# A change to a kernel

A Trainium2 kernel in raw Bass. Each change is traced through the code before it is run; then its result is given, and at the end why.

## The inputs

From the reference program:

~~~python
kernel_name = 'mk_vit_tower_cls_d2_tok_img1024_r4_f848ba'
~~~

The reference program's inputs, by name, type and shape:

~~~text
x: float32 [16, 3, 96, 96]
cls_tok: float32 [1, 1, 256]
L0_tok_W: float32 [256, 768]
L0_tok_b: float32 [256]
L0_tok_cls_token: float32 [1, 1, 256]
L0_tok_pos_embed: float32 [1, 37, 256]
L0_attn_Wq: float32 [256, 256]
L0_attn_Wk: float32 [256, 256]
L0_attn_Wv: float32 [256, 256]
L0_attn_Wo: float32 [256, 256]
L0_attn_lambda_q1: float32 [16]
L0_attn_lambda_k1: float32 [16]
L0_attn_lambda_q2: float32 [16]
L0_attn_lambda_k2: float32 [16]
L0_attn_ln_w: float32 [32]
L0_attn_ln_b: float32 [32]
L0_ffn_weight: float32 [256, 256]
L0_ffn_disha: float32 [64, 256]
L1_attn_q_proj: float32 [256, 256]
L1_attn_k_proj: float32 [256, 256]
L1_attn_v_proj: float32 [256, 256]
L1_attn_o_proj: float32 [256, 256]
L1_ffn_W_router: float32 [256, 4]
L1_ffn_W1: float32 [4, 256, 1024]
L1_ffn_b1: float32 [4, 1024]
L1_ffn_Wo: float32 [1024, 256]
L1_ffn_bo: float32 [256]
L1_ffn_ln_gamma: float32 [256]
L1_ffn_ln_beta: float32 [256]
~~~

## The kernel

This version passes the check below. Parts that the changes do not touch are left out, as marked.

~~~python
from contextlib import ExitStack
import math
import numpy as np
import concourse.bass as bass
from concourse import mybir
F32 = mybir.dt.float32
F32R = mybir.dt.float32r
BF16 = mybir.dt.bfloat16
ALU = mybir.AluOpType
ACT = mybir.ActivationFunctionType
AX = mybir.AxisListType.X
P = 128
B, CIN, IMG, PATCH = 16, 3, 96, 16
NP = IMG // PATCH
PD = CIN * PATCH * PATCH
S = NP * NP + 2
E = 256
EC = E // P
PC = PD // P
G = 2
GB = B // G
TT = 102
GT = 3
GN = GT * TT
NT = G * GT
N = G * GN
H0, D0 = 8, 16
H1, D1 = 16, 16
HC = H1 // EC
KT = 3
KC = -(-H1 // KT)
KR = KT * S
VW = D1 + 1
NX = 4
FF = 1024
FC = FF // P
PAIRS = B // 2
HALF = 64
LAMBDA_INIT = 0.8 - 0.6 * math.exp(-0.3 * 12)
RMS_EPS, LN_EPS, LN_EPS_OUT = 1e-8, 1e-5, 1e-12
SCALE0 = 1.0 / D0 ** 0.25
SCALE1 = 1.0 / D1 ** 0.5
MASKED = -1e30
NORMS = 5
NV = 4
ROWS = 3 + NP * NP + 1
CONSTS = {"lam": 4 * D0, "lnwb": 2, "hmask": HC, "vmask": KT * D1, "causal": S, "rowsel": P, "ident": P}
ROUTE_FROM = PAIRS // G - 1
EARLY_CHUNKS = 2
TOK_LOADS = 3
WARM_UP = 9
PAIR_EARLY = {NT: 0, NT + 1: 1}
KEYS_EARLY = {(NT - 1, 0): (0, (0, 1, 2)), (NT - 1, 1): (0, (3, 4, 5)), (NT - 1, 2): (0, (6, 7)),
              (NT - 1, 3): (1, (0, 1, 2)), (NT - 1, 4): (1, (3, 4, 5, 6, 7))}
QK_LATE = {0: (2, 3), 1: (0,), 2: (1,)}
def routes(slot):
    at = [2 * (t + t // GT) for t in range(NT)]
    return [(t, slot - at[t]) for t in reversed(range(NT)) if 0 <= slot - at[t] < 4]
def slot_of(p, half):
    return 2 * (p - ROUTE_FROM) + half
def pairs_of(t):
    return (t // GT) * (PAIRS // G) + -(-min((t % GT + 1) * TT, GB * S) // (2 * S))
def tower_kernel(nc, patches, tok_w, rows_sel, const, wqkv, rope, w0, wq1, wk1, wv1, wo1, vones, wr, w1, b1,
                 low, wo2, tail, out):
    with ExitStack() as ctx:
        def sb(name, shape, dt=F32):
            return ctx.enter_context(nc.sbuf_tensor(name, shape, dt))
        def sem(name):
            return ctx.enter_context(nc.semaphore(name))
        bank = [ctx.enter_context(nc.psum_tensor(f"bank{i}", [P, 512], F32)) for i in range(8)]
        const_sb = sb("const_sb", [P, sum(CONSTS.values())])
        part, at = {}, 0
        for name, width in CONSTS.items():
            part[name] = const_sb[:, at:at + width]
            at += width
        lam_sb = part["lam"].rearrange("p (a b d) -> p a b d", a=2, b=2)
        lnwb_sb, hmask_sb, ident = part["lnwb"], part["hmask"], part["ident"]
        vmask_sb = part["vmask"][0:KR].rearrange("p (j e) -> p j e", j=KT)
        causal_f, rowsel_f = part["causal"][0:S], part["rowsel"][0:S]
        wq1_sb = sb("wq1_sb", [P, EC, E])
        wk1_sb = sb("wk1_sb", [P, EC, E])
        wv1_sb = sb("wv1_sb", [P, EC, E])
        wo1_sb = sb("wo1_sb", [P, EC, E])
        causal_sb = sb("causal_sb", [S, S], BF16)
        rowsel_sb = sb("rowsel_sb", [S, P], BF16)
        identb = sb("identb", [P, P], BF16)
        wr_sb = sb("wr_sb", [P, EC, NX])
        w1_sb = sb("w1_sb", [P, EC, NX, FF])
        b1_sb = sb("b1_sb", [2 * NX, FF])
        b1_parts = sb("b1_parts", [2 * NX, FF], F32R)
        low_sb = sb("low_sb", [2 * NX, 2])
        wo2_sb = sb("wo2_sb", [P, FC, E])
        tail_sb = sb("tail_sb", [P, 3 * E + NX])
        bo_sb = tail_sb[:, 0:E]
        gamma_sb = tail_sb[:, E:2 * E]
        beta_sb = tail_sb[:, 2 * E:3 * E]
        tie_sb = tail_sb[:, 3 * E:3 * E + NX]
        expo = sb("expo", [P, 16])
        h = sb("h", [P, NT, E])
        xn = sb("xn", [P, NT, E])
        x1T = sb("x1T", [P, EC, N])
        qT = sb("qT", [P, G, EC, GN])
        aT1 = sb("aT1", [P, EC, N])
        x3T = sb("x3T", [P, EC, N])
        stats = sb("stats", [P, NORMS, NT, 6])
        mean = sb("mean", [P, NORMS, NT, 2])
        vare = sb("vare", [P, NORMS, NT, 1])
        rstd = sb("rstd", [P, NORMS, NT, 1])
        lam_p = sb("lam_p", [P, 2, D0])
        lam_e = sb("lam_e", [P, 2])
        neg_lam = sb("neg_lam", [P, 1])
        lnwb_s = sb("lnwb_s", [P, 2])
        pool_b = sb("pool_b", [P, FC * N])
        hT = pool_b[:, :].rearrange("p (c n) -> p c n", c=FC)
        patches_sb = pool_b[:, 0:PC * N].rearrange("p (t c n) -> p t c n", t=NT, c=PC)
        ms = sb("ms", [P, 2, 2, H0])
        x3 = sb("x3", [P, 2, 2, EC, KT, S])
        vb = sb("vb", [KR, 2, KC, 2, KT, VW])
        prob = sb("prob", [P, 2, EC, HC, S])
        smx = sb("smx", [P, 2, EC, HC])
        pT = sb("pT", [KR, 2, KC, P])
        oc = sb("oc", [P, 2, H1, VW])
        orc = sb("orc", [P, H1])
        on = sb("on", [P, 2, E])
        lmax = sb("lmax", [P, 1])
        lcand = sb("lcand", [P, NX])
        oh = sb("oh", [P, 2, 2, NX], BF16)
        ohT = sb("ohT", [2 * NX, N], F32R)
        early = ExitStack()
        def sb_early(name, shape, dt=F32):
            return early.enter_context(nc.sbuf_tensor(name, shape, dt))
# ... lines 132 to 158 left out
        early.close()
        xm_hi = sb("xm_hi", [P, EC, NX, N], F32R)
        xm_lo = sb("xm_lo", [P, EC, NX, N], F32R)
        w_hi = sb("w_hi", [P, 2, EC * NX, P], F32R)
        w_lo = sb("w_lo", [P, 2, EC * NX, P], F32R)
        x3_hi = sb("x3_hi", [P, 2, EC, TT], F32R)
        x3_lo = sb("x3_lo", [P, 2, EC, TT])
# ... lines 166 to 204 left out
        pv_done, pv_copied, on_ready = sem("pv_done"), sem("pv_copied"), sem("on_ready")
        ot_done, ot_copied = sem("ot_done"), sem("ot_copied")
        logit_done, oh_ready, ohb_done = sem("logit_done"), sem("oh_ready"), sem("ohb_done")
        xm_ready, ohT_copied = sem("xm_ready"), sem("ohT_copied")
        w_hi_ready, w_lo_ready, b1_ready = sem("w_hi_ready"), sem("w_lo_ready"), sem("b1_ready")
        x3_split = sem("x3_split")
        ff_done, ff_ready, y_done = sem("ff_done"), sem("ff_ready"), sem("y_done")
        xbo_ready, hb_ready, yo_ready, y_taken = sem("xbo_ready"), sem("hb_ready"), sem("yo_ready"), sem("y_taken")
        def tile_cols(t):
            return slice(t * TT, (t + 1) * TT)
        def pair_cols(p, i):
            b = 2 * p + i
            at = (b // GB) * GN + (b % GB) * S
            return slice(at, at + S)
        block = ctx.enter_context(nc.Block())
        @block.sync
        def _(sp):
# ... lines 222 to 234 left out
            for dst, src in ((wq1_sb, wq1), (wk1_sb, wk1), (wv1_sb, wv1), (wo1_sb, wo1), (vb, vones),
                             (wr_sb, wr), (b1_sb, b1), (low_sb, low)):
                sp.dma_start(dst[:], src).then_inc(d_l1, 16)
            sp.dma_start(w1_sb[:], w1).then_inc(d_w1, 16)
            sp.dma_start(wo2_sb[:], wo2).then_inc(d_w1, 16)
            sp.dma_start(tail_sb[:], tail).then_inc(d_tail, 16)
            for t in range(NT):
                sp.wait_ge(yo_ready, t + 1)
                sp.dma_start(out[tile_cols(t), :], yo[0:TT, t % 2, :]).then_inc(d_out[t % 2], 16)
            sp.wait_ge(d_out[0], 16 * (NT // 2))
            sp.wait_ge(d_out[1], 16 * (NT // 2))
        @block.tensor
        def _(pe):
            mm = nc.tensor.matmul
            def turn(k, t, src, psum, rows_=TT):
                for c in range(EC):
                    last = nc.tensor.transpose(psum[:, c * P:c * P + rows_], src[0:rows_, c * P:(c + 1) * P],
                                               ident[0:rows_, 0:rows_])
                last.then_inc(turned[k], 1)
            def keep_warm(n):
                for _ in range(n):
                    mm(bank[7][:, :], still[:, 0:P], still[:, :], start=True, stop=True)
            def project(t, chunks):
                if chunks[0] == 0:
# ... lines 259 to 261 left out
                for c in chunks:
                    if t == 0 and c % (PC // TOK_LOADS) == 0:
                        pe.wait_ge(d_tok[c * TOK_LOADS // PC], 16)
                    mm(bank[2][0:TT, 0:E], patches_sb[:, t, c, :], tok_w_sb[:, c, :], start=(c == 0), stop=False)
                if chunks[-1] == PC - 1:
                    if t == 0:
                        pe.wait_ge(d_rows, 16)
                    mm(bank[2][0:TT, 0:E], sel_sb[:, tile_cols(t)], rows_sb[:, :],
                       start=False, stop=True).then_inc(proj_done, 1)
            def to_qkv(t):
# ... lines 272 to 278 left out
                for c in range(EC):
                    if t == 0:
                        pe.wait_ge(d_qkv[c], 16)
                    last = mm(bank[0][0:TT, :], xT0[:, c, :], wqkv_sb[:, c, 0:2 * E],
                              start=(c == 0), stop=(c == EC - 1))
                last.then_inc(qkv_done, 1)
                for c in range(EC):
                    last = mm(bank[1][0:TT, 0:E], xT0[:, c, :], wqkv_sb[:, c, 2 * E:3 * E],
                              start=(c == 0), stop=(c == EC - 1))
                last.then_inc(qkv_done, 1)
            def to_wo(t):
# ... lines 290 to 299 left out
                for c in range(EC):
                    last = mm(bank[3][0:TT, 0:E], aT[:, c, :], wo0_sb[:, c, :], start=(c == 0), stop=(c == EC - 1))
                last.then_inc(wo_done, 1)
            def to_ffn(t):
                pe.wait_ge(xn_ready[1], t + 1)
                turn(2, t, xn[:, t, :], bank[5])
                if t + 3 < NT:
                    project(t + 3, range(0, 2))
                pe.wait_ge(copied[2], t + 1)
                pe.wait_ge(wo_added, t + 1)
                for c in range(EC):
                    last = mm(bank[3][0:TT, 0:E], xTf[:, c, :], wf_sb[:, c, :], start=(c == 0), stop=(c == EC - 1))
                last.then_inc(ffn_done, 1)
            def to_second(t):
                pe.wait_ge(xn_ready[2], t + 1)
                if t:
                    pe.wait_ge(copied[3], t)
                turn(3, t, xn[:, t, :], bank[6])
            def qk_unit(g, i, o):
                w, c_out = (wq1_sb, i) if i < EC else (wk1_sb, i - EC)
                if g and i == EC:
                    pe.wait_ge(copied[3], NT)
                if g and i < EC:
                    pe.wait_ge(qk1_copied, 2 * EC + i + 1)
                for c in range(EC):
                    last = mm(o[:, 0:GN], w[:, c, c_out * P:(c_out + 1) * P],
                              x1T[:, c, g * GN:(g + 1) * GN], start=(c == 0), stop=(c == EC - 1))
                last.then_inc(qk1_done, 1)
            def values(p):
                pe.wait_ge(x3_ready, p + 1)
                if p:
                    pe.wait_ge(v1_copied, p)
                for i in range(2):
                    for c in range(EC):
                        last = mm(bank[7][0:KR, i * E:(i + 1) * E],
                                  x3[:, p % 2, i, c, :, :].rearrange("p j k -> p (j k)"), wv1_sb[:, c, :],
                                  start=(c == 0), stop=(c == EC - 1))
                last.then_inc(v1_done, 1)
            def scores(p):
                g = 2 * p // GB
                pe.wait_ge(qk1_copied, 2 * EC * (g + 1))
                if p:
                    pe.wait_ge(s1_sub, p)
                for c in range(EC):
                    o = bank[c][:, 0:HC * S]
                    mm(o, rowsel_sb[:, :], causal_sb[:, :].unsqueeze(1).to_broadcast([S, HC, S]),
                       start=True, stop=False, skip_group_check=True)
                    for i in range(2):
                        b = (2 * p + i) % GB
                        last = mm(bank[c][HALF * i:HALF * i + S, 0:HC * S], qT[:, g, c, b * S:(b + 1) * S],
                                  km[g][:, c, b, :, :], start=False, stop=(i == 1), skip_group_check=True)
                last.then_inc(s1_done, 1)
            def turn_probs(p):
                pe.wait_ge(p1_ready, p + 1)
                if p:
                    pe.wait_ge(pv_copied, p)
                else:
                    pe.wait_ge(ffn_added, NT)
                pf = prob[:, p % 2, :, :, :].rearrange("p c h k -> p (c h k)")
                for c in range(KC):
                    r = KR if c < KC - 1 else S
                    last = nc.tensor.transpose(bank[2 + c // 4][0:r, (c % 4) * P:(c % 4 + 1) * P],
                                               pf[:, c * KR:c * KR + r], ident[:, :])
                last.then_inc(pt_done, 1)
            def mix_values(p):
                pe.wait_ge(pt_copied_a, p + 1)
                pe.wait_ge(pt_copied_v, p + 1)
                pe.wait_ge(v1_copied, p + 1)
                for c in range(KC):
                    r, w = (KR, KT * VW) if c < KC - 1 else (S, VW)
                    at = (c % 4) * 2 * KT * VW
                    o = bank[2 + c // 4][0:HALF + S, at:at + 2 * KT * VW].rearrange("p (i w) -> p i w", i=2)
                    last = mm(o[:, :, 0:w], pT[0:r, p % 2, c, 0:HALF + S],
                              vb[0:r, p % 2, c, :, :, :].rearrange("p i j w -> p i (j w)")[:, :, 0:w],
                              start=True, stop=True)
                last.then_inc(pv_done, 1)
            def turn_mixed(p):
                pe.wait_ge(on_ready, p + 1)
                if p:
                    pe.wait_ge(ot_copied, p)
                for c in range(EC):
                    last = nc.tensor.transpose(bank[4][:, c * P:(c + 1) * P], on[:, p % 2, c * P:(c + 1) * P],
                                               ident[:, :])
                last.then_inc(ot_done, 1)
            def route(t, step_):
                if step_ == 0:
                    pe.wait_ge(ot_copied, pairs_of(t))
                    if t == 0:
                        pe.wait_ge(qk1_copied, 2 * EC * G)
                    if t:
                        pe.wait_ge(copied[4], t)
                    for c in range(EC):
                        last = mm(bank[5][0:TT, 0:E], aT1[:, c, tile_cols(t)], wo1_sb[:, c, :],
                                  start=(c == 0), stop=(c == EC - 1))
                    last.then_inc(wo1_done, 1)
                elif step_ == 1:
                    pe.wait_ge(xn_ready[3], t + 1)
                    turn(4, t, xn[:, t, :], bank[5])
                elif step_ == 2:
                    pe.wait_ge(copied[4], t + 1)
                    if t:
                        pe.wait_ge(xm_ready, t)
                        pe.wait_ge(ohT_copied, t)
                    for c in range(EC):
                        last = mm(bank[6][0:TT, 0:NX], x3T[:, c, tile_cols(t)], wr_sb[:, c, :],
                                  start=(c == 0), stop=(c == EC - 1))
                    last.then_inc(logit_done, 1)
                else:
                    pe.wait_ge(oh_ready, t + 1)
                    for e in range(NX):
                        mm(bank[6][:, e * TT:(e + 1) * TT], oh[0:TT, t % 2, 0, e:e + 1].to_broadcast([TT, P]),
                           identb[0:TT, 0:TT], start=True, stop=True)
                    mm(bank[6][0:2 * NX, NX * TT:NX * TT + TT],
                       oh[0:TT, t % 2, :, :].rearrange("p a x -> p (a x)"), identb[0:TT, 0:TT],
                       start=True, stop=True).then_inc(ohb_done, 1)
            pe.wait_ge(still_ready, 1)
            keep_warm(WARM_UP)
            project(0, range(PC))
            keep_warm(WARM_UP)
            pe.wait_ge(d_const, 16)
            for t in range(-1, NT + 2):
                if t in PAIR_EARLY:
                    scores(PAIR_EARLY[t])
                    values(PAIR_EARLY[t])
                if 1 <= t <= NT:
                    to_wo(t - 1)
                if t >= 2:
                    to_second(t - 2)
                if t == NT - 1:
                    pe.wait_ge(qkv_copied, 2 * NT)
                    qk_unit(0, EC + 1, bank[4])
                    qk_unit(0, 1, bank[0])
                if t + 1 < NT:
                    to_qkv(t + 1)
                if t == -1:
                    project(1, range(PC))
                if 1 <= t <= NT:
                    to_ffn(t - 1)
                if 2 <= t + 2 < NT:
                    project(t + 2, range(2 if t else 0, PC))
                if t == NT - 2:
                    pe.wait_ge(d_l1, 16 * 8)
                    pe.wait_ge(copied[3], GT)
                    qk_unit(0, EC, bank[7])
                    qk_unit(0, 0, bank[2])
            def experts(g, f):
                n = g * FC + f
                cols = slice(g * GN, (g + 1) * GN)
                if f == 0:
                    pe.wait_ge(xm_ready, GT * (g + 1))
                    pe.wait_ge(ohT_copied, GT * (g + 1))
                if n >= 2:
                    pe.wait_ge(ff_ready, n - 1)
                if n == 0:
                    pe.wait_ge(b1_ready, 1)
                o = bank[n % 2][:, 0:GN]
                mm(o, b1_parts[:, f * P:(f + 1) * P], ohT[:, cols], start=True, stop=False)
                for w, x in ((w_hi, xm_hi), (w_hi, xm_lo), (w_lo, xm_hi)):
                    if w is w_hi:
                        pe.wait_ge(w_hi_ready, n + 1)
                    else:
                        pe.wait_ge(w_lo_ready, n + 1)
                    for e in range(NX):
                        for c in range(EC):
                            last = mm(o, w[:, n % 2, c * NX + e, :], x[:, c, e, cols], start=False,
                                      stop=(w is w_lo and e == NX - 1 and c == EC - 1))
                last.then_inc(ff_done, 1)
            def down(t):
                pe.wait_ge(ff_ready, FC * (t // GT + 1))
                if t >= 2:
                    pe.wait_ge(y_taken, t - 1)
                for f in range(FC):
                    last = mm(bank[2 + t % 2][0:TT, 0:E], hT[:, f, tile_cols(t)], wo2_sb[:, f, :],
                              start=(f == 0), stop=(f == FC - 1))
                last.then_inc(y_done, 1)
            for p in range(PAIRS):
                ahead = 1 <= p < PAIRS - 1
                if ahead:
                    scores(p + 1)
                for t, step_ in routes(slot_of(p - 1, 1)):
                    route(t, step_)
                turn_probs(p)
# ... lines 482 to 485 left out
                if p:
                    turn_mixed(p - 1)
                for t, step_ in routes(slot_of(p, 0)):
                    route(t, step_)
                if p == PAIRS - 1:
                    pe.wait_ge(d_w1, 32)
                    experts(0, 0)
                mix_values(p)
            experts(0, 1)
            for t, step_ in routes(slot_of(PAIRS - 1, 1)):
                route(t, step_)
            turn_mixed(PAIRS - 1)
            for t, step_ in routes(slot_of(PAIRS, 0)):
                route(t, step_)
            for f in range(EARLY_CHUNKS, FC):
                experts(0, f)
                for t, step_ in routes(slot_of(PAIRS, 0) + f - EARLY_CHUNKS + 1):
                    route(t, step_)
            for f in range(FC):
                experts(1, f)
                if f % 2 and f // 2 < GT:
                    down(f // 2)
            for t in range(GT, NT):
                down(t)
        @block.scalar
        def _(act):
            fn = nc.scalar.activation
            def turn_out(k, t, psum, dst, **affine):
                act.wait_ge(turned[k], t + 1)
                fn(dst, psum[:, 0:EC * P].rearrange("p (c n) -> p c n", c=EC)[:, :, 0:TT],
                   ACT.Identity if affine else ACT.Copy, **affine).then_inc(copied[k], 1)
            def h_copy(t):
                act.wait_ge(proj_done, t + 1)
                fn(h[0:TT, t, :], bank[2][0:TT, 0:E], ACT.Copy).then_inc(h_ready, 1)
            def squares(t):
                act.wait_ge(att_ready, t + 1)
                fn(attsq[0:TT, :], att[0:TT, :], ACT.Square).then_inc(sq_ready, 1)
            def qkv_out(t):
                act.wait_ge(qkv_done, 2 * t + 1)
                if t >= 1:
                    act.wait_ge(rope_ready, t)
                if t >= 2:
                    act.wait_ge(prodv_ready, t - 1)
                    act.wait_ge(att_ready, t - 1)
                fn(qk[0:TT, :], bank[0][0:TT, :], ACT.Copy).then_inc(qkv_copied, 1)
                if t:
                    squares(t - 1)
                act.wait_ge(qkv_done, 2 * t + 2)
                fn(v0[0:TT, t % 2, :], bank[1][0:TT, 0:E], ACT.Copy).then_inc(qkv_copied, 1)
            def exps(t):
                act.wait_ge(s0_ready, t + 1)
                fn(s0[0:TT], s0[0:TT], ACT.Exp, scale=SCALE0).then_inc(p0_ready, 1)
            def queries_out(g, c, psum, n):
                act.wait_ge(qk1_done, n)
                fn(qT[:, g, c, :], psum[:, 0:GN], ACT.Copy).then_inc(qk1_copied, 1)
            def keys_out(g, c, psum, n, heads=range(HC)):
                act.wait_ge(qk1_done, n)
                src = psum[:, 0:GB * S].rearrange("p (b k) -> p b k", b=GB)
                for j in heads:
                    last = fn(km[g][:, c, :, j, :], src, ACT.Copy, scale=hmask_sb[:, j:j + 1])
                if HC - 1 in heads:
                    last.then_inc(qk1_copied, 1)
            def keys_early(t, place):
                if (t, place) in KEYS_EARLY:
                    c, heads = KEYS_EARLY[t, place]
                    keys_out(0, c, bank[(7, 4)[c]], (1, 3)[c], heads)
            def probs(p):
                act.wait_ge(s1_sub, p + 1)
                x = prob[:, p % 2, :, :, :]
                fn(x, x, ACT.Exp, scale=SCALE1).then_inc(p1_ready, 1)
            def probs_out(p):
                act.wait_ge(pt_done, p + 1)
                if p >= 2:
                    act.wait_ge(pv_done, p - 1)
                fn(pT[:, p % 2, 0:4, :], bank[2][0:KR, :].rearrange("p (c n) -> p c n", c=4),
                   ACT.Copy).then_inc(pt_copied_a, 1)
# ... lines 562 to 575 left out
            def mixed_turned(p):
                act.wait_ge(ot_done, p + 1)
                at = pair_cols(p, 0).start
                fn(aT1[:, :, at:at + 2 * S].rearrange("p c (i n) -> p c i n", i=2),
                   bank[4][:, 0:EC * P].rearrange("p (c i n) -> p c i n", c=EC, i=2)[:, :, :, 0:S],
                   ACT.Copy).then_inc(ot_copied, 1)
            def route(t, step_):
                if step_ == 1:
                    turn_out(4, t, bank[5], x3T[:, :, tile_cols(t)])
                elif step_ == 3:
                    act.wait_ge(ohb_done, t + 1)
                    fn(ohT[:, tile_cols(t)], bank[6][0:2 * NX, NX * TT:NX * TT + TT], ACT.Copy).then_inc(ohT_copied, 1)
            def weights_up(n):
                if n >= 2:
                    act.wait_ge(ff_done, n - 1)
                f = n % FC
                fn(w_hi[:, n % 2, :, :], w1_sb[:, :, :, f * P:(f + 1) * P].rearrange("p c x n -> p (c x) n"),
                   ACT.Copy).then_inc(w_hi_ready, 1)
# ... lines 594 to 596 left out
            for t in range(-1, NT + 2):
# ... lines 598 to 605 left out
                if t >= 2:
                    turn_out(3, t - 2, bank[6], x1T[:, :, tile_cols(t - 2)])
                keys_early(t, 2)
                if t in PAIR_EARLY:
# ... lines 610 to 627 left out
            def experts(g, f):
                n = g * FC + f
                act.wait_ge(ff_done, n + 1)
                fn(hT[:, f, g * GN:(g + 1) * GN], bank[n % 2][:, 0:GN], ACT.Gelu).then_inc(ff_ready, 1)
            for p in range(PAIRS):
                for t, step_ in routes(slot_of(p - 1, 1)):
                    route(t, step_)
                probs_out(p)
                if 1 <= p < PAIRS - 1:
                    probs(p + 1)
                if p < EC:
                    keys_out(1, p, bank[5 + p], 2 * EC + p + 1, range(HC // 2))
                if p:
                    mixed_turned(p - 1)
                for t, step_ in routes(slot_of(p, 0)):
                    route(t, step_)
                if p == PAIRS - 1:
                    weights_up(1)
                    experts(0, 0)
                mixed_out(p)
                if p < EC:
                    keys_out(1, p, bank[5 + p], 2 * EC + p + 1, range(HC // 2, HC))
                if p == PAIRS - 2:
                    act.wait_ge(d_w1, 32)
                    weights_up(0)
# ... lines 653 to 655 left out
            experts(0, 1)
            for t, step_ in routes(slot_of(PAIRS - 1, 1)):
                route(t, step_)
            mixed_turned(PAIRS - 1)
            for t, step_ in routes(slot_of(PAIRS, 0)):
                route(t, step_)
            for f in range(EARLY_CHUNKS, FC):
                weights_up(f + 1)
                experts(0, f)
                for t, step_ in routes(slot_of(PAIRS, 0) + f - EARLY_CHUNKS + 1):
                    route(t, step_)
            for f in range(FC):
                if f + 1 < FC:
                    weights_up(FC + f + 1)
                experts(1, f)
        @block.vector
        def _(dve):
            tt, ts, red = nc.vector.tensor_tensor, nc.vector.tensor_scalar, nc.vector.tensor_reduce
            count = [0]
            r = slice(0, TT)
            def mark(ins):
                count[0] += 1
                ins.then_inc(s_v, 1)
                return count[0]
            def need(n):
                dve.wait_ge(s_v, n)
            def step(ins):
                need(mark(ins))
            def moments_1(k, t, src):
                return mark(nc.vector.bn_stats(stats[r, k, t, :], src))
            def moments_2(k, t, n):
                need(n)
                return mark(nc.vector.bn_aggr(mean[r, k, t, :], stats[r, k, t, :]))
            def moments_3(k, t, n, eps):
                need(n)
                ts(vare[r, k, t, :], mean[r, k, t, 1:2], eps, None, ALU.add).then_inc(var_ready[k], 1)
            def moments(k, t, src, eps):
                moments_3(k, t, moments_2(k, t, moments_1(k, t, src)), eps)
            def normed(k, t, src, dst):
                dve.wait_ge(rstd_ready[k], t + 1)
                ts(dst, src, mean[r, k, t, 0:1], rstd[r, k, t, :], ALU.subtract, ALU.mult).then_inc(xn_ready[k], 1)
            def prepare():
                dve.wait_ge(d_const, 16)
                step(tt(lam_p[:], lam_sb[:, :, 0, :], lam_sb[:, :, 1, :], ALU.mult))
                red(lam_e[:, :], lam_p[:], AX, ALU.add).then_inc(s_lam, 1)
                step(ts(lnwb_s[:, :], lnwb_sb[:, :], 1.0 - LAMBDA_INIT, None, ALU.mult))
                dve.wait_ge(s_lame, 1)
                step(tt(neg_lam[:], lam_e[:, 1:2], lam_e[:, 0:1], ALU.subtract))
                step(ts(neg_lam[:], neg_lam[:], -LAMBDA_INIT, None, ALU.add))
                nc.vector.memset(oc[:], 1.0).then_inc(dve_setup, 1)
            def halves(x):
                return x.rearrange("p (n a d) -> p n a d", n=H0, a=2)
            q, k_ = halves(qk_c[r, 0:E]), halves(qk_c[r, E:2 * E])
            av = att[r, :].rearrange("p (n e) -> p n e", n=H0)
            mx, sm, rc = (small[r, i] for i in range(3))
            def added(k, t, done, psum, gone):
                dve.wait_ge(done, t + 1)
                tt(h[r, t, :], h[r, t, :], psum[r, 0:E], ALU.add).then_inc(gone, 1)
                dve.wait_ge(gone, t + 1)
                moments(k, t, h[r, t, :], LN_EPS)
            def softmax_in(p):
                dve.wait_ge(s1_done, p + 1)
                if p >= 2:
                    dve.wait_ge(pt_done, p - 1)
                for c in range(EC):
                    sc = bank[c][:, 0:HC * S].rearrange("p (h k) -> p h k", h=HC)
                    m = smx[:, p % 2, c, :]
                    step(red(m, sc, AX, ALU.max))
                    last = tt(prob[:, p % 2, c], sc, m.unsqueeze(2).to_broadcast([P, HC, S]), ALU.subtract)
                last.then_inc(s1_sub, 1)
            def values(p):
                dve.wait_ge(v1_done, p + 1)
                if p >= 2:
                    dve.wait_ge(pv_done, p - 1)
                nf = KC - 1
                for i in range(2):
                    src = bank[7][0:KR, i * E:i * E + nf * KT * D1].rearrange("p (c j e) -> p c j e", c=nf, j=KT)
                    tt(vb[:, p % 2, 0:nf, i, :, 0:D1], src, vmask_sb[:, :, :].unsqueeze(1).to_broadcast([KR, nf, KT, D1]),
                       ALU.mult)
                    last = nc.vector.tensor_copy(vb[0:S, p % 2, nf, i, 0, 0:D1],
                                                 bank[7][0:S, i * E + nf * KT * D1:(i + 1) * E])
                last.then_inc(v1_copied, 1)
            def attend(t):
                here, before, after = 0 <= t < NT, 1 <= t <= NT, t + 1 < NT
                if here:
                    step(tt(prod[r, 0], q[:, :, 0, :].unsqueeze(2).to_broadcast([TT, H0, H0, D0]),
                            k_[:, :, 0, :].unsqueeze(1).to_broadcast([TT, H0, H0, D0]), ALU.mult))
                    summed = mark(red(s0[r, 0], prod[r, 0], AX, ALU.add))
                if t >= 2:
                    dve.wait_ge(ffn_done, t - 1)
# ... lines 746 to 757 left out
                if here:
                    dve.wait_ge(prod1_ready, t + 1)
                    second = mark(red(s0[r, 1], prod[r, 1], AX, ALU.add))
                if after:
                    m = moments_2(0, t + 1, m)
                if t >= 2:
                    m2 = moments_2(2, t - 2, m2)
                if here:
                    need(summed)
                    need(second)
                    top = mark(red(mx, s0[r], AX, ALU.max))
                if after:
                    moments_3(0, t + 1, m, LN_EPS)
# ... lines 771 to 780 left out
                    if t == NT:
                        dve.wait_ge(d_l1, 16 * 8)
                    softmax_in(PAIR_EARLY[t])
                    values(PAIR_EARLY[t])
                if here:
                    dve.wait_ge(p0_ready, t + 1)
                    dve.wait_ge(qkv_copied, 2 * t + 2)
                    step(red(sm, s0[r], AX, ALU.add))
                    step(nc.vector.reciprocal(rc, sm))
                    step(ts(rc[:, 1, :], rc[:, 1, :], neg_lam[r, :], None, ALU.mult))
                    step(tt(s0[r], s0[r], rc.unsqueeze(3).to_broadcast([TT, 2, H0, H0]), ALU.mult))
                    tt(amix[r], s0[r, 0], s0[r, 1], ALU.add).then_inc(amix_ready, 1)
                    dve.wait_ge(amix_ready, t + 1)
                    if before:
                        dve.wait_ge(attn_ready, t)
                    tt(prodv[r, 0:NV], amix[r, 0:NV].unsqueeze(2).to_broadcast([TT, NV, 2 * D0, H0]),
                       v0[r, t % 2, :].rearrange("p (m e) -> p e m", m=H0).unsqueeze(1)
                       .to_broadcast([TT, NV, 2 * D0, H0]), ALU.mult).then_inc(prodv_mine, 1)
                if before:
                    dve.wait_ge(wo_done, t)
                    tt(h[r, t - 1, :], h[r, t - 1, :], bank[3][r, 0:E], ALU.add).then_inc(wo_added, 1)
                if here:
                    dve.wait_ge(prodv_mine, t + 1)
                    red(av[:, 0:NV, :], prodv[r, 0:NV], AX, ALU.add)
                if before:
                    dve.wait_ge(wo_added, t)
                    moments(1, t - 1, h[r, t - 1, :], LN_EPS)
                if here:
                    dve.wait_ge(prodv_ready, t + 1)
                    red(av[:, NV:H0, :], prodv[r, NV:H0], AX, ALU.add).then_inc(att_ready, 1)
                if before:
                    normed(1, t - 1, h[r, t - 1, :], xn[r, t - 1, :])
                if after:
                    dve.wait_ge(qkv_copied, 2 * t + 3)
                    if t == -1:
                        dve.wait_ge(d_rope, 16)
                    cos = rope_sb[r, t + 1, 0, :].unsqueeze(1).to_broadcast([TT, 4 * H0, D0])
                    turned_c = mark(tt(qk_c[r, :].rearrange("p (g d) -> p g d", d=D0),
                                       qk[r, :].rearrange("p (g d) -> p g d", d=D0), cos, ALU.mult))
                if here:
                    dve.wait_ge(sq_ready, t + 1)
                    step(red(ms[r, t % 2, 0, :], attsq[r, :].rearrange("p (n e) -> p n e", n=H0), AX, ALU.add))
                    ts(ms[r, t % 2, 0, :], ms[r, t % 2, 0, :], 1.0 / (2 * D0), RMS_EPS,
                       ALU.mult, ALU.add).then_inc(ms_ready, 1)
                if after:
                    need(turned_c)
                    dve.wait_ge(rope_s_ready, t + 2)
                    tt(qk_c[r, :], qk_c[r, :], qk_s[r, :], ALU.add).then_inc(rope_ready, 1)
                if after:
                    dve.wait_ge(rope_ready, t + 2)
            def probs_out(p):
                dve.wait_ge(pt_done, p + 1)
                nc.vector.tensor_copy(pT[:, p % 2, 4, :], bank[3][0:KR, 0:P])
                nc.vector.tensor_copy(pT[0:S, p % 2, 5, :], bank[3][0:S, P:2 * P]).then_inc(pt_copied_v, 1)
            def mixed(p):
                dve.wait_ge(pv_copied, p + 1)
                if p >= 2:
                    dve.wait_ge(ot_done, p - 1)
                if p:
                    dve.wait_ge(on_ready, p)
                step(nc.vector.reciprocal(orc[:, :], oc[:, p % 2, :, D1]))
                tt(on[:, p % 2, :].rearrange("p (h e) -> p h e", h=H1), oc[:, p % 2, :, 0:D1],
                   orc[:, :].unsqueeze(2).to_broadcast([P, H1, D1]), ALU.mult).then_inc(on_ready, 1)
            def route(t, step_):
                if step_ == 0:
                    added(3, t, wo1_done, bank[5], wo1_added)
                elif step_ == 1:
                    normed(3, t, h[r, t, :], xn[r, t, :])
                elif step_ == 2:
                    dve.wait_ge(logit_done, t + 1)
                    step(red(lmax[r, :], bank[6][r, 0:NX], AX, ALU.max))
                    step(nc.vector.scalar_tensor_tensor(out=lcand[r, :], in0=bank[6][r, 0:NX], scalar=lmax[r, :],
                                                        in1=tie_sb[r, :], op0=ALU.is_equal, op1=ALU.mult))
                    step(red(lmax[r, :], lcand[r, :], AX, ALU.max))
                    ts(oh[r, t % 2, 0, :], lcand[r, :], lmax[r, :], None, ALU.is_equal)
                    ts(oh[r, t % 2, 1, :], lcand[r, :], lmax[r, :], None, ALU.is_equal).then_inc(oh_ready, 1)
                    dve.wait_ge(oh_ready, t + 1)
                else:
                    dve.wait_ge(ohT_copied, t + 1)
                    dve.wait_ge(x3_split, t + 1)
                    for x, src in ((xm_hi, x3_hi[:].bitcast(F32)), (xm_lo, x3_lo)):
                        for c in range(EC):
                            last = tt(x[:, c, :, tile_cols(t)],
                                      bank[6][:, 0:NX * TT].rearrange("p (x n) -> p x n", x=NX),
                                      src[:, t % 2, c, :].unsqueeze(1).to_broadcast([P, NX, TT]), ALU.mult)
                    last.then_inc(xm_ready, 1)
            def bias_parts():
                step(nc.vector.tensor_copy(b1_parts[:, :], b1_sb[:, :]))
                step(ts(b1_sb[:, :], b1_sb[:, :], low_sb[:, 0:1], None, ALU.mult))
                nc.vector.scalar_tensor_tensor(out=b1_parts[:, :], in0=b1_parts[:, :].bitcast(F32),
                                               scalar=low_sb[:, 1:2], in1=b1_sb[:, :],
                                               op0=ALU.mult, op1=ALU.add).then_inc(b1_ready, 1)
            def weights_low(n):
                dve.wait_ge(w_hi_ready, n + 1)
                f = n % FC
                tt(w_lo[:, n % 2, :, :], w1_sb[:, :, :, f * P:(f + 1) * P].rearrange("p c x n -> p (c x) n"),
                   w_hi[:, n % 2, :, :].bitcast(F32), ALU.subtract).then_inc(w_lo_ready, 1)
            nc.vector.memset(still[:, :], 0.0).then_inc(still_ready, 1)
            prepare()
            attend(-1)
            for t in range(NT + 2):
                attend(t)
            for p in range(PAIRS):
                ahead = 1 <= p < PAIRS - 1
                if ahead:
                    softmax_in(p + 1)
                if p == ROUTE_FROM:
                    dve.wait_ge(d_tail, 16)
                probs_out(p)
                for t, step_ in routes(slot_of(p - 1, 1)):
                    if step_ == 3:
                        route(t, step_)
                if ahead:
                    values(p + 1)
                elif p:
                    weights_low(0)
                for t, step_ in routes(slot_of(p, 0)):
                    route(t, step_)
                if p == PAIRS - 1:
                    weights_low(1)
                for t, step_ in routes(slot_of(p, 1)):
                    if step_ == 1:
                        route(t, step_)
                mixed(p)
                if p == 1:
                    bias_parts()
            weights_low(2)
            for t, step_ in routes(slot_of(PAIRS, 0)):
                route(t, step_)
            def finish(t):
                dve.wait_ge(y_done, t + 1)
                dve.wait_ge(xbo_ready, t + 1)
                tt(y[r, t % 2, :], bank[2 + t % 2][r, 0:E], xbo[r, t % 2, :], ALU.add).then_inc(y_taken, 1)
                dve.wait_ge(y_taken, t + 1)
                moments(4, t, y[r, t % 2, :], LN_EPS_OUT)
                normed(4, t, y[r, t % 2, :], y[r, t % 2, :])
                dve.wait_ge(xn_ready[4], t + 1)
                step(tt(y[r, t % 2, :], y[r, t % 2, :], gamma_sb[r, :], ALU.mult))
                dve.wait_ge(hb_ready, t + 1)
                if t >= 2:
                    dve.wait_ge(d_out[t % 2], 16 * (t // 2))
                tt(yo[r, t % 2, :], y[r, t % 2, :], hb[r, t % 2, :], ALU.add).then_inc(yo_ready, 1)
                dve.wait_ge(yo_ready, t + 1)
            for f in range(EARLY_CHUNKS, FC):
                weights_low(f + 1)
                for t, step_ in routes(slot_of(PAIRS, 0) + f - EARLY_CHUNKS + 1):
                    route(t, step_)
            for f in range(FC):
                if f + 1 < FC:
                    weights_low(FC + f + 1)
                if f % 2 == 0 and 2 <= f and f // 2 - 1 < GT:
                    finish(f // 2 - 1)
            for t in range(GT, NT):
                finish(t)
        @block.gpsimd
        def _(pool):
# ... lines 937 to 946 left out
            def power(k, t):
                pool.wait_ge(var_ready[k], t + 1)
                tt(rstd[r, k, t, :], vare[r, k, t, :], expo[r, 0:1], ALU.pow).then_inc(rstd_ready[k], 1)
            q = qk_c[r, 0:E].rearrange("p (n a d) -> p n a d", n=H0, a=2)
            k_ = qk_c[r, E:2 * E].rearrange("p (n a d) -> p n a d", n=H0, a=2)
            def products(t):
                pool.wait_ge(rope_ready, t + 1)
                tt(prod[r, 1], q[:, :, 1, :].unsqueeze(2).to_broadcast([TT, H0, H0, D0]),
                   k_[:, :, 1, :].unsqueeze(1).to_broadcast([TT, H0, H0, D0]), ALU.mult).then_inc(prod1_ready, 1)
            def value_products(t):
                pool.wait_ge(amix_ready, t + 1)
                nv = H0 - NV
                tt(prodv[r, NV:H0], amix[r, NV:H0].unsqueeze(2).to_broadcast([TT, nv, 2 * D0, H0]),
                   v0[r, t % 2, :].rearrange("p (m e) -> p e m", m=H0).unsqueeze(1).to_broadcast([TT, nv, 2 * D0, H0]),
                   ALU.mult).then_inc(prodv_ready, 1)
# ... lines 962 to 974 left out
            def rms_power(t):
                pool.wait_ge(ms_ready, t + 1)
                tt(ms[r, t % 2, 1, :], ms[r, t % 2, 0, :], expo[r, 0:H0], ALU.pow).then_inc(rms_ready, 1)
            def repeat(p):
                if p % (PAIRS // G) == 0:
                    pool.wait_ge(copied[3], GT * (2 * p // PAIRS + 1))
                if p >= 2:
                    pool.wait_ge(v1_done, p - 1)
                for i in range(2):
                    for c in range(EC):
                        last = nc.gpsimd.tensor_copy(
                            x3[:, p % 2, i, c],
                            x1T[:, c, pair_cols(p, i)].unsqueeze(1).to_broadcast([P, KT, S]))
                last.then_inc(x3_ready, 1)
            def route(t, step_):
                if step_ == 0:
                    power(3, t)
                elif step_ == 1:
                    pool.wait_ge(copied[4], t + 1)
                    if t >= 2:
                        pool.wait_ge(xm_ready, t - 1)
                    nc.gpsimd.tensor_copy(x3_hi[:, t % 2], x3T[:, :, tile_cols(t)]).then_inc(s_p, 1)
                    pool.wait_ge(s_p, t + 2)
                    tt(x3_lo[:, t % 2], x3T[:, :, tile_cols(t)], x3_hi[:, t % 2].bitcast(F32),
                       ALU.subtract).then_inc(x3_split, 1)
            for t in range(-1, NT + 2):
# ... lines 1001 to 1018 left out
                if t in (NT - 1, NT):
                    repeat(t - (NT - 1))
            for p in range(PAIRS):
                if p + 2 < PAIRS:
                    repeat(p + 2)
                for half in range(2):
                    for t, step_ in routes(slot_of(p, half)):
                        route(t, step_)
            pool.wait_ge(d_tail, 16)
            def residual(t):
                pool.wait_ge(xn_ready[3], t + 1)
                if t >= 2:
                    pool.wait_ge(yo_ready, t - 1)
                tt(xbo[r, t % 2, :], xn[r, t, :], bo_sb[r, :], ALU.add).then_inc(xbo_ready, 1)
                tt(hb[r, t % 2, :], h[r, t, :], beta_sb[r, :], ALU.add).then_inc(hb_ready, 1)
            for slot in range(slot_of(PAIRS, 0), 2 * (NT + 1)):
                for t, step_ in routes(slot):
                    route(t, step_)
            residual(0)
# ... lines 1038 to 1042 left out
def rope_tables():
    inv = (1.0 / np.float32(10000.0) ** (np.arange(0, D0, 2, dtype=np.float32) / np.float32(D0))).astype(np.float32)
    slot = np.arange(N) % GN
    pos = (slot % S).astype(np.float32)
    f = pos[:, None] * inv[None, :]
    cos, sin = np.cos(f), np.sin(f)
    t = np.stack([np.concatenate([cos, cos], 1), np.concatenate([-sin, sin], 1)], 1).astype(np.float32)
    return np.ascontiguousarray(t.reshape(NT, TT, 2, D0).transpose(1, 0, 2, 3))
def kernel(x, cls_tok, L0_tok_W, L0_tok_b, L0_tok_cls_token, L0_tok_pos_embed, L0_attn_Wq, L0_attn_Wk,
           L0_attn_Wv, L0_attn_Wo, L0_attn_lambda_q1, L0_attn_lambda_k1, L0_attn_lambda_q2,
# ... lines 1053 to 1058 left out
    def chunks(w):
        w = a(w)
        return np.ascontiguousarray(w.reshape(w.shape[0] // P, P, w.shape[1]).transpose(1, 0, 2))
    def tiled(v, reps):
        return np.concatenate([a(v)] * reps, axis=0)
    pt = a(x).reshape(B, CIN, NP, PATCH, NP, PATCH).transpose(0, 2, 4, 1, 3, 5).reshape(B, NP * NP, PD)
    slots = np.zeros((G, GN, PD), np.float32)
# ... lines 1066 to 1070 left out
    for g in range(G):
        for n in range(GB * S):
            s = n % S
            for row in ([0], [1, 3], [2, 3 + s - 1])[min(s, 2)]:
                sel[row, g * GN + n] = 1.0
    rows = np.concatenate([a(cls_tok).reshape(1, E), a(L0_tok_cls_token).reshape(1, E),
# ... lines 1077 to 1090 left out
    rowsel = (part[None, :] % HALF == np.arange(S)[:, None]).astype(np.float32)
    w1 = np.ascontiguousarray(a(L1_ffn_W1).reshape(NX, EC, P, FF).transpose(2, 1, 0, 3))
    low = np.array([[0.0, 1.0]] * NX + [[1.0, -1.0]] * NX, np.float32)
    tie = np.arange(NX, 0, -1).astype(np.float32)
    tail = np.concatenate([a(L1_ffn_bo), a(L1_ffn_ln_gamma), a(L1_ffn_ln_beta), tie])
    tail = np.ascontiguousarray(np.broadcast_to(tail[None, :], (P, tail.size)))
    small = {"lam": lam, "lnwb": lnwb, "hmask": hmask, "vmask": vmask, "causal": causal, "rowsel": rowsel,
             "ident": np.eye(P, dtype=np.float32)}
    const, at = np.zeros((P, sum(CONSTS.values())), np.float32), 0
    for name, width in CONSTS.items():
        v = small[name].reshape(small[name].shape[0], width)
# ... lines 1102 to 1113 left out
    for name, v in arrays.items():
        v = np.ascontiguousarray(v)
        named[f"in_{name}"] = v
        args.append(nc.dram_tensor(f"in_{name}", v.shape, mybir.dt.from_np(v.dtype), kind="ExternalInput").ap())
    args.append(nc.dram_tensor("out_0", (N, E), F32, kind="ExternalOutput").ap())
    tower_kernel(nc, *args)
    res = run_bass_kernel_spmd(nc, [named], core_ids=[0])
    got = a(res.results[0]["out_0"]).reshape(G, GN, E)[:, 0:GB * S].reshape(B, S, E)
    return np.ascontiguousarray(got)
~~~

## The check

Each version is built for the chip and then run in the instruction-level simulator with its race detector on. The run must end, and the outputs must be finite and agree with the reference within bounds. A version can fail by a data race, a semaphore race, a deadlock, NaN or inf, wrong values, a read of memory that it has not written, or a refusal by the build. The simulator fills memory that was never written with NaN and refuses most reads of bytes that still belong to an earlier tile.

## Change 1, to the kernel above

~~~diff
--- before.py
+++ after.py
@@ -56,6 +56,8 @@
 def routes(slot):
     at = [2 * (t + t // GT) for t in range(NT)]
     return [(t, slot - at[t]) for t in reversed(range(NT)) if 0 <= slot - at[t] < 4]
+def logits_by(slot):
+    return sum(2 * (t + t // GT) + 2 <= slot for t in range(NT))
 def slot_of(p, half):
     return 2 * (p - ROUTE_FROM) + half
 def pairs_of(t):
@@ -377,6 +379,8 @@
                 pe.wait_ge(on_ready, p + 1)
                 if p:
                     pe.wait_ge(ot_copied, p)
+                if logits_by(slot_of(p, 1)):
+                    pe.wait_ge(oh_ready, logits_by(slot_of(p, 1)))
                 for c in range(EC):
                     last = nc.tensor.transpose(bank[4][:, c * P:(c + 1) * P], on[:, p % 2, c * P:(c + 1) * P],
                                                ident[:, :])
@@ -397,15 +401,18 @@
                     turn(4, t, xn[:, t, :], bank[5])
                 elif step_ == 2:
                     pe.wait_ge(copied[4], t + 1)
+                    pe.wait_ge(ot_copied, min(t + t // GT + 1 + ROUTE_FROM, PAIRS))
                     if t:
-                        pe.wait_ge(xm_ready, t)
-                        pe.wait_ge(ohT_copied, t)
+                        pe.wait_ge(oh_ready, t)
                     for c in range(EC):
-                        last = mm(bank[6][0:TT, 0:NX], x3T[:, c, tile_cols(t)], wr_sb[:, c, :],
+                        last = mm(bank[4][0:TT, 0:NX], x3T[:, c, tile_cols(t)], wr_sb[:, c, :],
                                   start=(c == 0), stop=(c == EC - 1))
                     last.then_inc(logit_done, 1)
                 else:
                     pe.wait_ge(oh_ready, t + 1)
+                    if t:
+                        pe.wait_ge(xm_ready, t)
+                        pe.wait_ge(ohT_copied, t)
                     for e in range(NX):
                         mm(bank[6][:, e * TT:(e + 1) * TT], oh[0:TT, t % 2, 0, e:e + 1].to_broadcast([TT, P]),
                            identb[0:TT, 0:TT], start=True, stop=True)
@@ -848,8 +855,8 @@
                     normed(3, t, h[r, t, :], xn[r, t, :])
                 elif step_ == 2:
                     dve.wait_ge(logit_done, t + 1)
-                    step(red(lmax[r, :], bank[6][r, 0:NX], AX, ALU.max))
-                    step(nc.vector.scalar_tensor_tensor(out=lcand[r, :], in0=bank[6][r, 0:NX], scalar=lmax[r, :],
+                    step(red(lmax[r, :], bank[4][r, 0:NX], AX, ALU.max))
+                    step(nc.vector.scalar_tensor_tensor(out=lcand[r, :], in0=bank[4][r, 0:NX], scalar=lmax[r, :],
                                                         in1=tie_sb[r, :], op0=ALU.is_equal, op1=ALU.mult))
                     step(red(lmax[r, :], lcand[r, :], AX, ALU.max))
                     ts(oh[r, t % 2, 0, :], lcand[r, :], lmax[r, :], None, ALU.is_equal)
~~~

### Trace

1. The diff, hunk by hunk.
 - `logits_by(slot)` is new: it counts tiles whose step 2 lies at or before a slot.
 - `turn_mixed(p)` on PE gains a wait on `oh_ready` before it writes bank 4.
 - PE `route` step 2 gains a wait on `ot_copied`, swaps `xm_ready`/`ohT_copied` for `oh_ready >= t`, and writes `bank[4][0:TT, 0:NX]` instead of bank 6.
 - PE `route` step 3 gains the two removed waits, before its writes to bank 6.
 - DVE `route` step 2 reads its logits from bank 4.

2. The schedule in numbers. NT=6, GT=3, PAIRS=8, ROUTE_FROM=8//2-1=3. The list `at` is 0, 2, 4, 8, 10, 12, so step 2 falls at slots 2, 4, 6, 10, 12, 14 and step 3 at 3, 5, 7, 11, 13, 15. `slot_of(p, 0)` is 2(p-3). Step 2 of tiles 0, 1, 2 therefore runs in PE iterations p=4, 5, 6. Tiles 3, 4, 5 run after the pair loop.

3. Can a logits matmul overwrite bank 4 while ACT still reads a turned pair? In iteration p, PE issues `turn_mixed(p - 1)` and then `routes(slot_of(p, 0))`. The last pair written is p-1, and its copy raises `ot_copied` to p. The wait is `min(t + t // GT + 1 + ROUTE_FROM, PAIRS)`.
 - t=0 gives 4 and t=0 runs in p=4.
 - t=1 gives 5, t=2 gives 6.
 - t=3 gives min(8, 8)=8, and slot 10 follows `turn_mixed(7)`, whose copy is the eighth.
 - t=4 and t=5 give 9 and 10, cut to 8.
Every count equals the number of copies that must have happened, and `ot_copied` has a single incrementer, ACT.

4. Can `turn_mixed` overwrite logits that DVE still reads? The wait is on `logits_by(slot_of(p, 1))`.
 - p=3: slot 1 gives 0, so no wait is emitted, and no logits exist yet.
 - p=4: slot 3 gives 1. It runs in iteration 5, after tile 0's step 2 in iteration 4.
 - p=5: slot 5 gives 2; p=6: slot 7 gives 3; p=7: slot 9 gives 3.
Tile 3's logits at slot 10 come after `turn_mixed(7)`, so 3 is exact. For small p the slot is negative and the count 0. `oh_ready` is raised by the last `ts`, after both bank 4 readers have been waited for through `step(...)`. The read is over before the increment.

5. Can logits of tile t overwrite logits of tile t-1? `oh_ready >= t` means tiles 0 to t-1 have been taken. For t=4 at slot 12 the count is 4, raised by DVE at slot 10. There is no gap here.

6. Bank 4's earlier user is `qk_unit(0, EC + 1, bank[4])`, copied by `keys_out` under `qk1_copied`. `scores` waits for `2 * EC * (g + 1)` copies long before p=4. `experts` uses banks 0 and 1, `down` banks 2 and 3, `mix_values` banks 2 and 3, and `values` bank 7. The lines of the late group-1 units are left out, but `route(0, 0)` waits `qk1_copied >= 8`, so all of those copies precede any logits.

7. Bank 6 after the move: who stops step 3 of tile t from overwriting what ACT and DVE read for t-1? The waits `xm_ready >= t` and `ohT_copied >= t` now stand directly before those writes, and step 2 no longer touches the bank. For tile 0, the earlier contents are first-layer turns, finished by `copied[3] >= NT` in `qk_unit`, and group-1 projections, finished by the `qk1_copied >= 8` wait above.

8. Did the removed waits in step 2 also guard something else, such as `oh[t % 2]`? DVE writes slot t%2 at step 2 of t, while PE step 3 of t-2 reads that slot. On DVE, step 3 of t-2 comes earlier in the queue and begins with `dve.wait_ge(ohT_copied, t + 1)` for its own tile. ACT raised that after `ohb_done`, which sits on the last matmul reading `oh`; the Trainium skill says matmuls complete in program order. For t=2: tile 0's step 3 is in DVE iteration 5, and tile 2's step 2 is in iteration 6. For t=5: tile 3's step 3 is slot 11, tile 5's step 2 slot 14. The slot is free without the removed waits. `lmax` and `lcand` stay inside DVE, ordered by `step` and the closing `oh_ready` wait.

9. `x3_hi` and `x3_lo` are guarded on Pool by `xm_ready >= t - 1`, untouched. `xm_hi`, `xm_lo` and `ohT` use separate columns per tile, and `experts` has its own waits for them. Bank 5 is guarded by `copied[4]`, also unchanged.

10. Deadlock: does PE in step 2 wait for ACT, which waits for later PE work? In iteration p, ACT reaches `mixed_turned(p - 1)` after the routes of slot (p-1,1), `probs_out(p)`, `probs(p + 1)` and key copies. Their sources (`turn_probs(p)`, `scores(p + 1)`, earlier steps 1 and 3) are issued on PE earlier in iteration p or before. At the end, ACT runs `experts(0, 1)` and slot 9 before `mixed_turned(7)`, and PE issued both before `turn_mixed(7)`.
 The `oh_ready` wait in `turn_mixed(p)` follows `on_ready >= p + 1`; DVE's `mixed(p)` stands after `routes(slot_of(p, 0))`, so that wait is already met.
 The moved waits come later than before. At slot 13, PE needs `xm_ready >= 4`, raised by DVE at slot 11 after `weights_low(3)`, which needs only `ff_done >= 2` through ACT. No cycle appears.

11. PSUM rules. The skill says `first_mm` clears written-bits over the whole bank in each quadrant touched; 102 rows touch all four. No accumulation group is open in bank 4 then, since turns are finished and copied. The two logits matmuls are consecutive with `start=(c == 0)`. `scalar_tensor_tensor` has one PSUM tensor input, `tie_sb` being in SBUF. The output of 4 fp32 columns is legal, and no memory is added.

12. The weighing. The riskiest new access is the logits write to bank 4 between ACT's reads and the next turn. It is closed on one side by the `ot_copied` count from step 3 and on the other by `oh_ready` in `turn_mixed`. The likeliest slip was an off-by-one in either count, and all printed trips match. The forecast is that the version passes, with little risk left in the unseen lines.

Verdict before the run: it passes the check (chance of passing: 94 in 100).

### Result

The version passed the check.

## Why change 1 passed

A near version failed with a data race:

~~~text
PsumBankConflict: PSUM bank conflict (core 0): Activation READ(bank4) and the earlier PE WRITE(bank4) both use PSUM bank 4, partitions 0-31, and nothing orders them: the earlier instruction is PE instruction #302 and engine Activation is only synchronized with PE instructions through #298.
Prior Instruction I-553 :  PE Matmult out=[dt.float32@bank4_set:[[512, 102], [1, 4]]] in=[dt.float32@wr_sb_set+4:[[8, 128], [1, 4]], dt.float32@x3T_set+612:[[1224, 128], [1, 102]]] start_tensor_calc=False stop_tensor_calc=True tile_size=(128, 128) tile_position=(0, 0)  update:S[logit_done]++1
[cut]
~~~

From that version to this one:

~~~diff
--- before.py
+++ after.py
@@ -402,5 +402,5 @@
                 elif step_ == 2:
                     pe.wait_ge(copied[4], t + 1)
-                    pe.wait_ge(ot_copied, pairs_of(t))
+                    pe.wait_ge(ot_copied, min(t + t // GT + 1 + ROUTE_FROM, PAIRS))
                     if t:
                         pe.wait_ge(oh_ready, t)
~~~

The tightest place is the first logits write into bank 4. In iteration p=4, PE issues `turn_mixed(3)` and then step 2 of tile 0. ACT must copy pair 3 out of bank 4 before the logits land there, so `ot_copied` must reach 4. The line `pe.wait_ge(ot_copied, min(t + t // GT + 1 + ROUTE_FROM, PAIRS))` asks for 4, 5, 6, 8, 8, 8 over the six tiles, which is exactly the number of pairs turned by then.

The near version waited on `pairs_of(t)`, which gives 2, 3, 4, 6, 7, 8. That counts the pairs whose columns a tile needs, not the pairs that have passed through the bank. For tile 0 even `turn_mixed(3)` itself had only required 3. The message shows the result: the PE matmul that reads `x3T_set+612` and raises `logit_done` is tile 0's second chunk, and Activation's read of bank 4, likely `mixed_turned(3)`, is synchronized with PE only through #298, not #302.

The rule, from the message and the Trainium skill's PSUM page, is that two engines' accesses to one bank and quadrant must be ordered. In the other direction, `turn_mixed` waits on `oh_ready`, raised after both DVE reads.

On a chip. No chip run of this version is shown, and a pass in the simulator leaves that open.

The trace in hindsight. Step 3 decided it: it counted the copies each logits write needs and matched 4, 5, 6, 8, 8, 8 against the pairs turned, and the near version's run failed at its first tile. Step 10 also holds: `mixed(p)` follows DVE's step 2 in the queue, so the `oh_ready` wait in `turn_mixed` adds no cycle. The pass settles, for the simulator, the doubt over the moved bank 6 waits in steps 7 and 8. Steps 6 and 7 rest partly on left-out lines for the late group-1 units, and step 6 says so.

To carry over. When a small matmul output is moved into a PSUM bank that another stage cycles through, count how many times that stage has filled the bank by the point of each new write, and check that the wait covers its reader's last copy. A count of the data the new matmul needs can be smaller.
